# A change to a kernel

A Trainium2 kernel in Tile. Each change is traced through the code before it is run; then its result is given, and at the end why.

## The inputs

The reference program's inputs, by name, type and shape:

~~~text
x: float32 [6250, 48]
src: int32 [200000]
dst: int32 [200000]
edge_attr_16: float32 [200000, 16]
edge_attr_40: float32 [200000, 40]
edge_weight: float32 [200000]
node_type_119: int32 [6250]
node_vec: float32 [6250]
L0_gnn_Wq: float32 [4, 48, 48]
L0_gnn_gq: float32 [4, 48]
L0_gnn_bq: float32 [4, 48]
L0_gnn_Wk: float32 [4, 48, 48]
L0_gnn_gk: float32 [4, 48]
L0_gnn_bk: float32 [4, 48]
L0_gnn_Wm: float32 [4, 48, 48]
L0_gnn_Wu: float32 [4, 96, 48]
L0_gnn_go: float32 [4, 48]
L0_gnn_bo: float32 [4, 48]
L0_gnn_F1W: float32 [40, 48]
L0_gnn_F1b: float32 [48]
L0_gnn_F2W: float32 [48, 48]
L0_gnn_F2b: float32 [48]
L0_gnn_gn: float32 [48]
L0_gnn_bn: float32 [48]
L0_gnn_emb: float32 [119, 32]
L0_gnn_adapt: float32 [32, 32]
L1_gnn_W1: float32 [112, 128]
L1_gnn_b1: float32 [128]
L1_gnn_W2: float32 [128, 128]
L1_gnn_b2: float32 [128]
L1_gnn_W3: float32 [128, 48]
L1_gnn_b3: float32 [48]
~~~

## The kernel

This version passes the check below. Parts that the changes do not touch are left out, as marked.

~~~python
import math
from contextlib import ExitStack
import concourse.bass as bass
import concourse.tile as tile
from concourse import mybir
from concourse._compat import with_exitstack
from concourse.masks import make_identity
F32 = mybir.dt.float32
BF = mybir.dt.bfloat16
I32 = mybir.dt.int32
I16 = mybir.dt.int16
AF = mybir.ActivationFunctionType
OP = mybir.AluOpType
AX = mybir.AxisListType
PSUM = bass.MemoryType.PSUM
DRAM = bass.MemoryType.DRAM
P = 128
N, E, H = 6250, 200000, 48
NB = 49
NP = NB * P
J = 1564
EP = J * P
C = 40
CHUNKS = [(i * C, C) for i in range(38)] + [(1520, 24), (1544, 12), (1556, 8)]
CS = 16
GN = 10
RBF, EF, G, L, NEL = 40, 16, 32, 4, 119
HID = 128
CUT = 6.0
BIG = 1e30
ROUND = 12582912.0
def pj(t):
    return t.rearrange("(p j) w -> p j w", j=J)
def bp(t):
    return t.rearrange("(b p) w -> p b w", p=P)
@with_exitstack
def gnn_kernel(ctx: ExitStack, tc: tile.TileContext, A, out: bass.AP):
    nc = tc.nc
    V, S, T = nc.vector, nc.scalar, nc.tensor
    const = ctx.enter_context(tc.tile_pool(name="const", bufs=1))
    dram = ctx.enter_context(tc.tile_pool(name="dram", bufs=1, space=DRAM))
    edges_in = ExitStack()
    ends_pool = edges_in.enter_context(tc.tile_pool(name="ends", bufs=1))
    ends = {}
    for k, name in (("s", "src"), ("d", "dst")):
        ends[k] = ends_pool.tile([P, J], I32, name=f"ends_{k}")
        (nc.sync if k == "s" else nc.scalar).dma_start(ends[k], A[name].rearrange("(p j) -> p j", j=J))
    ew = ends_pool.tile([P, J], F32, name="ew")
    nc.sync.dma_start(ew, A["edge_weight"].rearrange("(p j) -> p j", j=J))
    Z = 23 * H
    zeros = ends_pool.tile([P, Z], F32, name="zeros")
    V.memset(zeros, 0.0)
    ident = const.tile([P, P], F32, name="ident")
# ... lines 54 to 62 stand in the diff
    ones_pp = const.tile([P, P], F32, name="ones_pp")
    V.memset(ones_pp, 1.0)
    node_i = const.tile([P, NB], I32, name="node_i")
    nc.gpsimd.iota(node_i, pattern=[[P, NB]], base=0, channel_multiplier=1)
    node_f = const.tile([P, NB], F32, name="node_f")
    V.tensor_copy(node_f, node_i)
    def row_of(name, src, w):
        t = const.tile([P, w], F32, name=name)
        nc.sync.dma_start(t, bass.AP(tensor=src.tensor, offset=src.offset, ap=[[0, P], [1, w]]))
        return t
    def copy_of(name, src):
        t = const.tile(list(src.shape), F32, name=name)
        nc.sync.dma_start(t, src)
        return t
    def column_of(name, src, w):
        t = const.tile([w, 1], F32, name=name)
        nc.sync.dma_start(t, src.rearrange("(w o) -> w o", o=1))
        return t
    x = const.tile([P, NB, H], F32, name="x")
    nc.sync.dma_start(x, bp(A["x"]))
# ... lines 83 to 89 stand in the diff
        return bass.AP(tensor=src.tensor, offset=src.offset, ap=[[0, P], [H, L], [1, H]])
    for i, n in enumerate("kq"):
        nc.sync.dma_start(wkq[:, :, i, :], A[f"L0_gnn_W{n}"].rearrange("l w o -> w l o"))
        for m, v in enumerate("gb"):
            nc.sync.dma_start(rows_kq[:, :, m, i, :], as_rows(A[f"L0_gnn_{v}{n}"]))
    for m, v in enumerate("gb"):
# ... lines 96 to 104 stand in the diff
    V.memset(f1w, 0.0)
    f1b = const.tile([2 * H, 1], F32, name="f1b")
    f2 = const.tile([2 * H + 3, 2, H], F32, name="f2")
    V.memset(f2, 0.0)
    for t in range(2):
        nc.sync.dma_start(f1w[t * RA:t * RA + RBF, t * H:(t + 1) * H], A["L0_gnn_F1W"])
        nc.sync.dma_start(f1w[t * RA + RBF:(t + 1) * RA, 2 * H + t:2 * H + t + 1], ones_pp[0:1, 0:1])
        nc.sync.dma_start(f1b[t * H:(t + 1) * H, :], A["L0_gnn_F1b"].rearrange("(w o) -> w o", o=1))
        nc.sync.dma_start(f2[t * H:(t + 1) * H, t, :], A["L0_gnn_F2W"])
        nc.sync.dma_start(f2[2 * H + t:2 * H + t + 1, t, :], ones_pp[0:1, 0:H])
        nc.sync.dma_start(f2[2 * H + 2:2 * H + 3, t, :], A["L0_gnn_F2b"].rearrange("(o w) -> o w", o=1))
    w1, w2, w3 = (copy_of(f"w{i}", A[f"L1_gnn_W{i}"]) for i in (1, 2, 3))
    b1, b2 = (column_of(f"b{i}", A[f"L1_gnn_b{i}"], HID) for i in (1, 2))
    W0 = H + G + 1
    WS, WD = 3 + RBF + W0, 3 + EF
    rows_a = dram.tile([EP, RA], F32, name="rows_a")
    seed = dram.tile([EP + NP, W0], F32, name="seed")
    JC = 40
    steps = dram.tile([P, JC], F32, name="steps")
    dst_steps = dram.tile([P * JC, JC], F32, name="dst_steps")
    rows = {k: dram.tile([EP, w], F32, name=f"rows_{k}") for k, w in (("s", WS), ("d", WD))}
    keyrow = dram.tile([J, P], I16, name="keyrow")
    lorow = dram.tile([J, P], BF, name="lorow")
    spread = {k: dram.tile([EP + NP, H], F32, name=f"spread_{k}") for k in "sd"}
    state0 = dram.tile([EP + 1, H + 1], F32, name="state0")
    state_a = dram.tile([EP + 1, H + 2], F32, name="state_a")
    state_h = dram.tile([EP + 1, H], F32, name="state_h")
    far0 = dram.tile([NP + P, H + 1], F32, name="far0")
    far_a = dram.tile([NP + P, H + 2], F32, name="far_a")
    far_h = dram.tile([NP + P, H], F32, name="far_h")
    tab0 = dram.tile([NP, W0], F32, name="tab0")
    tab_kv = dram.tile([NP, 2 * H + 1], F32, name="tab_kv")
    tab_q = dram.tile([NP, H], F32, name="tab_q")
# ... lines 138 to 146 left out
    em = ends_pool.tile([P, NB, H], F32, name="em")
    V.memset(em, 0.0)
    def cleared(table, queue, n=17):
        w = table.shape[1]
        i = Z // w
        while EP // P % i:
            i -= 1
        q = EP // P // i // n
        v = table[0:EP, :].rearrange("(c q p i) w -> p c q (i w)", c=n, q=q, i=i)
        for c in range(n):
            tc.keep_in_program_order(queue.dma_start(v[:, c], zeros[:, None, :i * w].to_broadcast([P, q, i * w])))
            yield
    lowest = ends_pool.tile([P, NB], F32, name="lowest")
    V.memset(lowest, -BIG)
    def no_far_sums():
        for far, st, w in ((far0, state0, H + 1), (far_a, state_a, H + 1), (far_h, state_h, H)):
            tc.keep_in_program_order(nc.sync.dma_start(far[0:NP, 0:w].rearrange("(p b) w -> p b w", b=NB),
                                                       zeros[:, None, :w].to_broadcast([P, NB, w])))
            nc.sync.dma_start(st[EP:EP + 1, 0:w], zeros[0:1, :w])
            yield
        nc.sync.dma_start(far_a[0:NP, H + 1:].rearrange("(p b) w -> p b w", b=NB), lowest[:, :, None])
        nc.sync.dma_start(state_a[EP:EP + 1, H + 1:], lowest[0:1, 0:1])
        yield
    def by_columns(pool, wid, w, name, cols=C, **kw):
        return pool.tile([P, cols, w], F32, name=name, **kw)[:, :wid, :]
    def by_features(pool, w, wid, name, cols=C, **kw):
        t = pool.tile([P, w, cols], F32, name=name, **kw)
        return t.rearrange("p f c -> p (f c)")[:, :w * wid].rearrange("p (f c) -> p f c", c=wid)
    def blocks(n=4, start=0, end=NB):
        for b0 in range(start, end, n):
            yield b0, min(n, end - b0)
    def turned(pool, psum, v, b0, nb, w, name, bufs, ps_bufs):
        ps = psum.tile([P, 4, P], F32, name="turn_ps", bufs=ps_bufs)
        for i in range(nb):
            tc.keep_in_program_order(T.transpose(ps[:w, i, :], v[:, b0 + i, :], ident))
        t = pool.tile([w, 4, P], F32, name=name, bufs=bufs)
        S.copy(t[:, :nb, :], ps[:w, :nb, :])
        return t
    def spread_rows(k, src, b0=0, nb=NB):
        for b in range(b0, b0 + nb):
            scatter(spread[k][:], start_at[k][:, b:b + 1], src[:, b - b0, :], f"spread_{k}")
    FG = 12
    def in_psum(psum, src, name):
        t = psum.tile([P, C], F32, name=name)[:, :src.shape[1]]
        S.copy(t, src)
        return t
    def factors(pool, name, fg=FG, cols=C):
# ... lines 194 to 196 left out
        def put(c, v):
# ... lines 198 to 202 left out
            S.copy(u[:, :, 1:], v[:, None, 1:].to_broadcast([P, fg, wid - 1]))
            return t
        return put
    def runs(psum, dst, fac, first, before_, w, put, fg=FG, cols=C):
        wid = dst.shape[2]
        flat = dst.rearrange("p f c -> p (f c)")
        for f0 in range(0, w, fg):
# ... lines 210 to 212 left out
            if before_ is not None:
                V.scalar_tensor_tensor(v[:, :n, 0], before_[:, f0:f0 + n], first, v[:, :n, 0],
                                       op0=OP.mult, op1=OP.add)
            V.tensor_tensor_scan(flat[:, f0 * wid:(f0 + n) * wid], fac[:, :n * wid],
                                 v.rearrange("p f c -> p (f c)")[:, :n * wid], 0.0, OP.mult, OP.add)
# ... lines 218 to 225 left out
    def copied(src):
        return lambda v, f0, n: S.copy(v, by_feature(src[:, :, f0:f0 + n]))
    cnt, start_at, end_at = {}, {}, {}
    for k in "sd":
        for d, name, dt in ((cnt, "cnt", F32), (start_at, "start_at", I32), (end_at, "end_at", I32)):
            d[k] = const.tile([P, NB], dt, name=f"{name}_{k}")
    AHEAD = 4
    NS = 4
    def one_hots(pool, rows_, lo, hi, j0, n, full):
        ol = pool.tile([P, full, P], BF, name="ol", bufs=2)[:, :n, :]
        V.tensor_tensor(ol, lo[:, j0:j0 + n, None].to_broadcast([P, n, P]),
                        rows_[:, None, :].to_broadcast([P, n, P]), op=OP.is_equal)
        oh = pool.tile([P, full, NB], BF, name="oh", bufs=2)[:, :n, :]
        V.tensor_tensor(oh, hi[:, j0:j0 + n, None].to_broadcast([P, n, NB]),
                        rows_[:, None, :NB].to_broadcast([P, n, NB]), op=OP.is_equal)
        return ol, oh
    def counted(pool, hist, rows_, lo, hi, ns, B):
        for j0 in range(0, J, B):
            n = min(B, J - j0)
            ol, oh = one_hots(pool, rows_, lo, hi, j0, n, B)
            for b in range(n):
                T.matmul(hist[:, b % ns, :NB], ol[:, b, :], oh[:, b, :],
                         start=(j0 + b < ns), stop=(j0 + b >= J - ns))
            yield
    def places(k, pool, psum, hist, ns, bases):
        of = pool.tile([P, ns, NB], F32, name="of")
# ... lines 252 to 257 left out
        T.matmul(earlier[:, :NB], before, n, start=True, stop=True)
# ... lines 259 to 261 left out
        T.matmul(total[:, :NB], ones_pp, n, start=True, stop=True)
# ... lines 263 to 265 left out
        V.tensor_tensor_scan(st, ones_pp[:, :NB], tot[:, :NB], 0.0, OP.mult, OP.add)
# ... lines 267 to 272 left out
    def run_ends(k, pool, st):
        f = pool.tile([P, 5, NB], F32, name="f")
        en, has, t, u, c = (f[:, i, :] for i in range(5))
        V.scalar_tensor_tensor(en, cnt[k], -1.0, st, op0=OP.add, op1=OP.add)
        V.tensor_scalar(has, cnt[k], 0.0, None, op0=OP.is_gt)
# ... lines 278 to 281 left out
        V.tensor_scalar(u, node_f, float(EP), None, op0=OP.add)
        choose(c, st, u, has)
        V.tensor_copy(start_at[k], c)
        V.memset(u, float(EP))
        choose(c, en, u, has)
        V.tensor_copy(end_at[k], c)
    def ranked(k, pool, big, psum, consts, lo, hi, key, keyrow, lorow, bases, pos):
        B = 8
        hs_ps = psum.tile([P, NS, NB], F32, name="hs_ps", bufs=1)
        T.matmul(hs_ps, ident, bases, start=True, stop=True)
        for j0 in range(0, J, B):
# ... lines 293 to 303 left out
            for b0 in range(0, n, NS):
                hs = big.tile([P, NS, NB], F32, name="hs")
                tc.keep_in_program_order(S.copy(hs, hs_ps[:, :, :NB]))
                for b in range(NS):
                    T.matmul(g[:, b0 + b, :], olt[:, b0 + b, :], hs[:, b, :], start=True, stop=True)
                for b in range(NS):
                    T.matmul(hs_ps[:, b, :NB], ol[:, b0 + b, :], oh[:, b0 + b, :], start=False, stop=True,
                             skip_group_check=True)
            up = big.tile([P, B], F32, name="up")[:, :n]
            same = big.tile([P, P], F32, name="same")
            for b in range(n):
                V.scalar_tensor_tensor(same, krow[:, b, :], key[:, j0 + b:j0 + b + 1], consts[:, 1],
                                       op0=OP.is_equal, op1=OP.mult, accum_out=up[:, b:b + 1])
            pick = big.tile([P, B, NB], F32, name="pick")[:, :n, :]
            V.tensor_mul(pick, oh, g)
            at = big.tile([P, B], F32, name="at")[:, :n]
            V.tensor_reduce(at, pick, AX.X, OP.add)
            V.tensor_add(pos[:, j0:j0 + n], at, up)
            yield
    def digits(pool, key, scratch):
        t = scratch.tile([P, J], I32, name="scratch")
        both = []
        for name, op, v in (("lo", OP.bitwise_and, P - 1), ("hi", OP.arith_shift_right, 7)):
# ... lines 327 to 329 left out
            both.append(d)
        return both
    def payload(pool, k, j0, attr, ends, ew):
        wid = min(CS, J - j0)
        s = slice(j0, j0 + wid)
        a = by_columns(pool, wid, attr.shape[1], f"a_{k}", CS)
        tc.keep_in_program_order(nc.sync.dma_start(a, pj(attr)[:, s, :]))
        r = by_columns(pool, wid, rows[k].shape[1], f"r_{k}", CS, bufs=3)
        tc.keep_in_program_order(S.copy(r[:, :, 3:3 + attr.shape[1]], a))
        S.copy(r[:, :, 0], ends[k][:, s])
        S.copy(r[:, :, 1], ends["d" if k == "s" else "s"][:, s])
        S.copy(r[:, :, 2], ew[:, s])
        return r
    def sort(k, attr, ends, ew, early=None, behind=None, more=None, beside=None):
        with tc.tile_pool(name=f"sort_{k}", bufs=1) as sp:
# ... lines 345 to 347 left out
            with tc.tile_pool(name=f"sort_hist_{k}", bufs=1) as hp, \
                    tc.tile_pool(name=f"sort_ps_{k}", bufs=1, space=PSUM) as psum:
                def as_rows():
                    for v, rows_ in ((key, keyrow), (lof, lorow)):
                        for j0 in range(0, J, P):
                            n = min(P, J - j0)
                            ps = psum.tile([P, P], F32, name="row_ps", bufs=1)
                            T.transpose(ps[:n, :], v[:, j0:j0 + n], ident)
                            t = hp.tile([P, P], rows_.dtype, name=f"row_{rows_.dtype}", bufs=4)
                            S.copy(t[:n, :], ps[:n, :])
# ... lines 358 to 361 left out
                V.tensor_copy(row_ps, row_i)
                lof = hp.tile([P, J], F32, name="lof")
                turn, first = as_rows(), early(sp, hp, psum) if early else iter(())
                for i, _ in enumerate(counted(hp, hist, row_ps, lo, hi, NS, 16)):
# ... lines 366 to 370 left out
                    next(first, None)
                for _ in (*turn, *first):
# ... lines 373 to 376 left out
            pos = sp.tile([P, J], I32, name="scratch")
            with tc.tile_pool(name=f"sort_io_{k}", bufs=2) as io, \
                    tc.tile_pool(name=f"rank_ps_{k}", bufs=1, space=PSUM) as psum, \
                    tc.tile_pool(name=f"rank_ps2_{k}", bufs=2, space=PSUM) as psum2:
                consts = psum.tile([P, 2, P], F32, name="consts")
                V.tensor_copy(consts[:, 0], row_i)
                V.tensor_scalar(consts[:, 1], rel_i, 0.0, None, op0=OP.is_lt)
# ... lines 384 to 390 left out
                for _ in range(AHEAD):
# ... lines 392 to 402 left out
                for _ in beside_:
                    pass
    fall_i = ends_pool.tile([P, 1], I32, name="fall_i")
    nsd = ends_pool.tile([P, J], F32, name="nsd")
    logm = const.tile([P, NB], F32, name="logm")
    t0 = ends_pool.tile([P, NB, W0], F32, name="t0")
    def shift(pool, by):
        t = pool.tile([P, P], F32, name=f"shift{by}", bufs=1)
        V.tensor_scalar(t, rel_i, float(-by), None, op0=OP.is_equal)
        return t
    def dst_order(pool, psum):
# ... lines 414 to 417 left out
        V.tensor_scalar(edge[:, 0:1], node_f[:, 0:1], float(P - 1), float(NP), op0=OP.is_equal, op1=OP.mult)
        V.tensor_scalar(edge[:, 1:2], node_f[:, 0:1], 0.0, -1.0, op0=OP.is_equal, op1=OP.mult)
        ps = psum.tile([P, P], F32, name="small_ps", bufs=1)
        T.matmul(ps[:, 0:1], shift(pool, 1), ends_of[:, 0:1], start=True, stop=True)
        T.matmul(ps[:, 1:2], shift(pool, -1), ends_of[:, 1:2], start=True, stop=True)
# ... lines 423 to 427 left out
        V.tensor_reduce(fall, nsd, AX.X, OP.max)
        ps = psum.tile([P, P], F32, name="small_ps", bufs=1)
        T.matmul(ps[:, 0:1], ones_pp, fall, start=True, stop=True)
# ... lines 431 to 434 left out
        V.tensor_scalar(nsd, nsd, fall, None, op0=OP.mult)
    def dst_runs(pool, psum):
# ... lines 437 to 443 left out
        ps = psum.tile([P, P], F32, name="small_ps", bufs=1)
        T.transpose(ps, df[:, 0:1].to_broadcast([P, P]), ident)
# ... lines 446 to 448 left out
        for b0 in range(0, NB, 7):
            t = pool.tile([P, 7, P], BF, name="less")
            V.tensor_tensor(t, firsts[:, None, :].to_broadcast([P, 7, P]),
                            node_f[:, b0:b0 + 7, None].to_broadcast([P, 7, P]), op=OP.is_lt)
            V.tensor_reduce(n[:, 0, b0:b0 + 7], t, AX.X, OP.add)
        at = pool.tile([P, NB], I32, name="at")
        got = pool.tile([P, NB, JC], F32, name="got")
        def below(i, table):
            V.tensor_scalar(n[:, i - 1], n[:, i - 1], -1.0, 0.0, op0=OP.add, op1=OP.max)
            if i == 2:
                V.scalar_tensor_tensor(n[:, 1], n[:, 0], float(JC), n[:, 1], op0=OP.mult, op1=OP.add)
            V.tensor_copy(at, n[:, i - 1])
            for b in range(NB):
                gather(got[:, b, :], table[:], at[:, b:b + 1])
            yield
            tc.keep_in_program_order(
                V.tensor_tensor(got, got, node_f[:, :, None].to_broadcast([P, NB, JC]), op=OP.is_lt))
            V.tensor_reduce(n[:, i], got, AX.X, OP.add)
# ... lines 467 to 469 left out
        V.memset(st[:, NB:], float(EP))
        V.scalar_tensor_tensor(st[:, :NB], n[:, 1], float(JC), n[:, 2], op0=OP.mult, op1=OP.add)
        V.scalar_tensor_tensor(st[:, :NB], n[:, 0], float(J - JC * JC), st[:, :NB], op0=OP.mult, op1=OP.add)
        ps = psum.tile([P, P], F32, name="small_ps", bufs=1)
        T.matmul(ps[:, :NB], shift(pool, 1), st[:, :NB], start=True, stop=False)
        T.matmul(ps[:, :NB], shift(pool, 1 - P), st[:, 1:], start=False, stop=True)
        V.tensor_sub(cnt["d"], ps[:, :NB], st[:, :NB])
        run_ends("d", pool, st[:, :NB])
    def node_table(pool, psum):
        V.tensor_mul(t0[:, :, 0:H], x, mult[:, :, None].to_broadcast([P, NB, H]))
        S.copy(t0[:, :, W0 - 1], mult)
        both = pool.tile([NEL, 2, G], F32, name="both")
        nc.sync.dma_start(both[:, 0], A["L0_gnn_emb"])
        ps = psum.tile([P, P], F32, name="small_ps", bufs=1)
        T.transpose(ps[:G, :NEL], both[:, 0], ident[:NEL, :NEL])
        turned_ = pool.tile([G, NEL], F32, name="emb_t")
        S.copy(turned_, ps[:G, :NEL])
        ps = psum.tile([P, P], F32, name="small_ps", bufs=1)
        T.matmul(ps[:NEL, :G], turned_, adapt, start=True, stop=True)
        S.copy(both[:, 1], ps[:NEL, :G])
        types = A["node_type_119"]
        for b0 in range(0, NB, 7):
            yield
            z = pool.tile([P, 7, P], I32, name="types", bufs=2)
            nc.sync.dma_start(z, bass.AP(tensor=types.tensor, offset=types.offset + b0 * P, ap=[[0, P], [1, 7 * P]]))
            is_type = pool.tile([P, 7, P], F32, name="is_type", bufs=2)
            V.tensor_scalar(is_type, z, node_f[:, 0:1], None, op0=OP.is_equal)
            ps = psum.tile([P, 7, 2, G], F32, name="emb_ps", bufs=1)
            for i in range(7):
                T.matmul(ps[:, i], is_type[:NEL, i, :], both, start=True, stop=True)
            S.copy(em[:, b0:b0 + 7, 0:G], ps[:, :, 0])
            S.copy(t0[:, b0:b0 + 7, H:H + G], ps[:, :, 1])
# ... lines 502 to 519 stand in the diff
        next(search)
        for _ in cleared(seed, nc.sync):
            pass
        yield
        dst_order(hp, psum)
        for _ in range(22):
            yield
        next(search)
        yield from node_table(hp, psum)
        for _ in range(18):
            yield
        next(search, None)
        for b in range(NB):
            scatter(seed[:], start_at["d"][:, b:b + 1], t0[:, b, :], "seed")
        weight_products(psum)
    def whole_seed():
        unsorted = nc.values_load(fall_i[0:1, 0:1], min_val=0, max_val=P)
        with tc.If(unsorted > 0), tc.tile_pool(name="whole_seed", bufs=2) as pool:
            for j0 in range(0, J, CS):
                t = by_columns(pool, min(CS, J - j0), W0, "t", CS)
                for j in range(t.shape[1]):
                    gather(t[:, j, :], tab0[:], ends["d"][:, j0 + j:j0 + j + 1])
                nc.sync.dma_start(pj(seed[0:EP, :])[:, j0:j0 + t.shape[1], :], t)
    SG = 27
    def expanded(pool, psum):
        fac = factors(pool, "fac", SG, CS)
        first = pool.tile([P, 1, W0], F32, name="first", bufs=1)
        gather(first[:, 0, :], tab0[:], ends["d"][:, 0:1])
        before = [first[:, 0, :]]
        def rest(j0, r):
            wid = r.shape[1]
            t = by_columns(pool, wid, W0, "seeds", CS)
            tc.keep_in_program_order(nc.sync.dma_start(t, pj(seed[0:EP, :])[:, j0:j0 + wid, :]))
            fac_, x0 = fac(j0 // CS, nsd[:, j0:j0 + wid]), 3 + RBF
            for f0 in range(0, W0, SG):
# ... lines 555 to 557 left out
                S.copy(r[:, :, x0 + f0:x0 + f0 + SG], by_column(f))
            before[0] = r[:, wid - 1, x0:]
        return rest
    def beside(pool):
        def clear():
            yield from cleared(spread["s"], nc.sync)
            yield from no_far_sums()
            yield from cleared(spread["d"], nc.sync)
        zero = clear()
        for i in range(-(-J // 8)):
            if 8 * i % CS == 0:
                r = payload(pool, "d", 8 * i, A["edge_attr_16"], ends, ew)
                nc.scalar.dma_start(pj(rows["d"][:])[:, 8 * i:8 * i + r.shape[1], :], r)
            if i % 5 == 4:
                next(zero, None)
            if i == 120:
                spread_rows("s", em)
            yield
    sort("s", A["edge_attr_40"], ends, ew, early, whole_seed, expanded, beside)
    unsorted = nc.values_load(fall_i[0:1, 0:1], min_val=0, max_val=P)
    with tc.If(unsorted > 0):
        sort("d", A["edge_attr_16"], ends, ew)
    edges_in.close()
    node = ctx.enter_context(tc.tile_pool(name="node", bufs=1))
    def numbers(name, g):
        return node.tile([P, 2 * GN], F32, name=name)[:, :g]
    def scratch(n):
        return node.tile([P, GN, H], F32, name="scratch", bufs=2)[:, :n, :]
    def layernorm(v, n):
        m = numbers("ln_m", n)
        V.tensor_reduce(m, v, AX.X, OP.add)
        V.tensor_scalar(m, m, 1.0 / H, None, op0=OP.mult)
        V.tensor_tensor(v, v, m[:, :, None].to_broadcast([P, n, H]), op=OP.subtract)
        sq = scratch(n)
        S.activation(sq, v, AF.Square)
        var = numbers("ln_var", n)
        V.tensor_reduce(var, sq, AX.X, OP.add)
        r = rsqrt_var(var, n)
        V.tensor_mul(v, v, r[:, :, None].to_broadcast([P, n, H]))
    def rsqrt_var(var, g):
        V.tensor_scalar(var, var, 1.0 / H, 1e-5, op0=OP.mult, op1=OP.add)
        return rsqrt(numbers("rs_r", g), numbers("rs_t", g), var)
    def rsqrt(r, t, var):
# ... lines 601 to 604 left out
        V.tensor_scalar(t, t, -0.5, 1.5, op0=OP.mult, op1=OP.add)
        V.tensor_mul(r, r, t)
        return r
    def affine(v, n, g, b):
        V.tensor_mul(v, v, g[:, None, :].to_broadcast([P, n, H]))
        V.tensor_add(v, v, b[:, None, :].to_broadcast([P, n, H]))
    def between(k, state, far_tab, w, *steps):
        own, far = (node.tile([P, NB * (H + 2)], F32, name=name)[:, :NB * w].rearrange("p (b w) -> p b w", w=w)
                    for name in ("own", "far"))
        for b in range(NB):
            if b == GN // 2:
# ... lines 616 to 620 left out
        groups = list(blocks(GN))
# ... lines 622 to 627 left out
    rd2 = const.tile([P, NB], F32, name="rd2")
    rd3 = const.tile([P, NB], F32, name="rd3")
    rcd = const.tile([P, NB], F32, name="rcd")
    def per_node(v, b0, n):
        return v[:, b0:b0 + n, None].to_broadcast([P, n, H])
    def degrees():
        d, t = (node.tile([P, NB], F32, name=f"deg{i}") for i in range(2))
        for rd, op in ((rd2, OP.max), (rd3, OP.add)):
# ... lines 636 to 640 left out
    ns = const.tile([P, J], F32, name="ns")
    other = const.tile([P, J], I32, name="other")
    seg0 = const.tile([P, 1], I32, name="seg0")
    far_at = const.tile([P, 1], I32, name="far_at")
    cont = const.tile([P, P], F32, name="cont")
    thru = const.tile([P, P], F32, name="thru")
    def segments_begin(k, pool):
        prev = pool.tile([P, 1], F32, name="seg_prev", bufs=1)
        V.memset(prev, -1.0)
        nc.sync.dma_start(prev[1:P, :], pj(rows[k][:])[0:P - 1, J - 1, 0:1])
        f = pool.tile([P, 1], F32, name="seg_first", bufs=1)
        nc.sync.dma_start(f, pj(rows[k][:])[:, 0, 0:1])
# ... lines 653 to 659 left out
    def segments_end(k, pool, psum, f, last):
        nxt = pool.tile([P, 1], F32, name="seg_next", bufs=1)
        V.memset(nxt, -1.0)
        nc.sync.dma_start(nxt[0:P - 1, :], pj(rows[k][:])[1:P, 0, 0:1])
        V.tensor_tensor(nxt, nxt, f, op=OP.not_equal)
        V.tensor_mul(nxt, nxt, ns[:, 0:1])
        none = pool.tile([P, 1], F32, name="seg_none", bufs=1)
        V.tensor_scalar(none, node_f[:, 0:1], float(NP), None, op0=OP.add)
# ... lines 668 to 673 left out
        V.tensor_tensor(t, f, last, op=OP.is_equal)
        V.tensor_mul(t, t, ns[:, 0:1])
        for dst, v in ((cont, ns[:, 0:1]), (thru, t)):
            ps = psum.tile([P, P], F32, name="cy_ps", bufs=1)
            T.transpose(ps, v.to_broadcast([P, P]), ident)
# ... lines 679 to 685 left out
    carried = const.tile([P, H + 2], F32, name="carried")
    def carries(pool, psum, last, w, softmax):
        ps = psum.tile([P, P], F32, name="cy_ps", bufs=1)
        T.transpose(ps[:w, :], last[:, :w], ident)
# ... lines 690 to 694 left out
        if softmax:
            ps_m = psum.tile([P, P], F32, name="cy_ps", bufs=1)
            T.transpose(ps_m, last[:, w:w + 1].to_broadcast([P, P]), ident)
# ... lines 698 to 700 left out
            V.tensor_scalar(pen, thru[:w, :], BIG, -BIG, op0=OP.mult, op1=OP.add)
            mrun = pool.tile([w, P + 1], F32, name="cy_mrun", bufs=1)
            V.memset(mrun[:, 0:1], -BIG)
            V.tensor_tensor_scan(mrun[:, 1:], pen, mt, -BIG, OP.add, OP.max)
# ... lines 705 to 712 left out
            V.tensor_tensor_scan(run[:, 1:], a, vt, 0.0, OP.mult, OP.add)
            m = pool.tile([w, P], F32, name="cy_mi", bufs=1)
            V.tensor_scalar(pen, cont[:w, :], BIG, -BIG, op0=OP.mult, op1=OP.add)
# ... lines 716 to 718 left out
            T.transpose(ps_b[:, :w], m, ident[:w, :w])
            V.tensor_copy(cin[:, w:w + 1], ps_b[:, 0:1])
        else:
            V.tensor_tensor_scan(run[:, 1:], thru[:w, :], vt, 0.0, OP.mult, OP.add)
        V.tensor_mul(vt, run[:, :P], cont[:w, :])
        ps_v = psum.tile([P, P], F32, name="cy_ps", bufs=1)
        T.transpose(ps_v[:, :w], vt, ident[:w, :w])
        V.tensor_copy(cin[:, :w], ps_v[:, :w])
    def first_rows(pool, table, name):
        t = pool.tile([P, H], F32, name=name, bufs=1)
        gather(t, table[:], seg0[:, 0:1])
        return t
    h = const.tile([P, NB, H], F32, name="h")
    V.tensor_scalar(logm, mult, 1.0, None, op0=OP.max)
    S.activation(logm, logm, AF.Ln)
    def gated_sums(ep, psum):
# ... lines 735 to 739 left out
        before = {"q": first_rows(ep, tab_q, "first"), "s": None, "prev": prev}
        X0 = 3 + RBF
        def begun(c):
            c0, wid = CHUNKS[c]
            s = slice(c0, c0 + wid)
            r = by_columns(ep, wid, WS, "r")
            nc.sync.dma_start(r, pj(rows["s"][:])[:, s, :])
            q = by_columns(ep, wid, H, "q")
            nc.sync.dma_start(q, pj(spread["s"][0:EP, :])[:, s, :])
            before["prev"] = segments_chunk(c0, wid, r, before["prev"])
            ra = by_columns(ep, wid, RA, "ra")
            S.copy(ra[:, :, 0:RBF], r[:, :, 3:X0])
            fac, first = factor(c, ns[:, s]), ns[:, c0:c0 + 1]
            kept[c] = r, ra, fac, first
            yield
            u = ep.tile([P, C], F32, name="u")[:, :wid]
            V.tensor_scalar(u, r[:, :, 2], 1.0 / (2.0 * CUT), None, op0=OP.mult)
            n = ep.tile([P, C], F32, name="n", bufs=1)[:, :wid]
            V.tensor_scalar(n, u, ROUND, None, op0=OP.add)
            V.tensor_scalar(n, n, -ROUND, None, op0=OP.add)
# ... lines 760 to 762 left out
            V.tensor_scalar(u, u, -1.0, 1.0, op0=OP.mult, op1=OP.add)
            V.scalar_tensor_tensor(u, r[:, :, 2], CUT, u, op0=OP.is_lt, op1=OP.mult)
            nc.gpsimd.tensor_tensor(r[:, :, X0:X0 + H], r[:, :, X0:X0 + H], u[:, :, None].to_broadcast([P, wid, H]),
                                    op=OP.mult)
            yield
            qf = by_features(ep, G, wid, "qf", bufs=1)
            runs(psum, qf, fac, first, before["q"], G, copied(q))
# ... lines 770 to 773 left out
            V.tensor_reduce(ra[:, :, RBF], q[:, :, :G], AX.X, OP.add)
            nc.scalar.dma_start(pj(rows_a[:])[:, s, :], ra)
        kept = {}
        for _ in begun(0):
            pass
        for c, (c0, wid) in enumerate(CHUNKS):
            s = slice(c0, c0 + wid)
            r, ra, fac, first = kept.pop(c)
# ... lines 782 to 784 left out
            S.copy(v[:, H, :], r[:, :, WS - 1])
            def pairs(i):
                return 4 * i, min(4, wid // 2 - 4 * i)
            def turn(i, _):
                k0, n = pairs(i)
                ps = psum.tile([2 * RA, 4, P], F32, name="ps_t")[:, :n]
                for k in range(n):
                    T.transpose(ps[:, k, :], two[:, k0 + k, :], ident)
                at = ep.tile([2 * RA, 4, P], F32, name="at")[:, :n]
                S.copy(at, ps)
                next(ahead, None)
                return at
            def hidden(i, at):
                n = pairs(i)[1]
                ps = psum.tile([2 * H + 2, 4, P], F32, name="ps_1")[:, :n]
                T.matmul(ps, f1w, at, start=True, stop=True)
# ... lines 801 to 804 left out
            def outer(i, hi):
                k0, n = pairs(i)
                ps = psum.tile([P, 4, 2, H], F32, name="ps_2")[:, :n]
                for k in range(n):
                    T.matmul(ps[:, k], hi[:, k, :], f2, start=True, stop=True)
# ... lines 810 to 812 left out
            for _ in ahead:
                pass
            if before["s"] is not None:
                V.scalar_tensor_tensor(v[:, :, 0], before["s"], first, v[:, :, 0], op0=OP.mult, op1=OP.add)
            sf = by_features(ep, H + 1, wid, "sf", bufs=1)
            flat, values = (t.rearrange("p f c -> p (f c)") for t in (sf, v))
            for f0 in range(0, H + 1, FG):
                j = slice(f0 * wid, min(f0 + FG, H + 1) * wid)
                V.tensor_tensor_scan(flat[:, j], fac[:, :j.stop - j.start], values[:, j], 0.0, OP.mult, OP.add)
            before["s"] = kept_last(ep, sf, "last_s")
            st = by_columns(ep, wid, H + 1, "st", bufs=1)
            S.copy(st, by_column(sf))
            nc.scalar.dma_start(pj(state0[0:EP, :])[:, s, :], st)
        return f, before["prev"], before["s"]
    with tc.tile_pool(name="e0", bufs=2) as ep:
        with tc.tile_pool(name="e0_ps", bufs=2, space=PSUM) as psum:
            f, last, sums = gated_sums(ep, psum)
        with tc.tile_pool(name="e0_ps2", bufs=1, space=PSUM) as psum:
            segments_end("s", ep, psum, f, last)
            carries(ep, psum, sums, H + 1, 0)
    def first_h(own, far, b0, n, _):
        v = h[:, b0:b0 + n, :]
        V.tensor_add(own, own, far)
        tot = numbers("tot", n)
        V.tensor_scalar(tot, own[:, :, H], 1e-8, None, op0=OP.max)
        V.reciprocal(tot, tot)
        V.tensor_mul(v, own[:, :, 0:H], tot[:, :, None].to_broadcast([P, n, H]))
        V.tensor_add(v, v, x[:, b0:b0 + n, :])
        layernorm(v, n)
        affine(v, n, gn, bn)
    def weighed(own, far, b0, n, _):
        top, e = numbers("top", n), node.tile([P, 2, GN], F32, name="e")[:, :, :n]
        V.tensor_max(top, own[:, :, H + 1], far[:, :, H + 1])
        d = node.tile([P, 2, GN], F32, name="d")[:, :, :n]
        for i, v in enumerate((own, far)):
            V.tensor_sub(e[:, i], v[:, :, H + 1], top)
        S.activation(e, e, AF.Exp)
        for i, v in enumerate((own, far)):
            V.tensor_mul(d[:, i], v[:, :, H], e[:, i])
        V.scalar_tensor_tensor(d[:, 0], d[:, 0], 1e-10, d[:, 1], op0=OP.add, op1=OP.add)
        V.reciprocal(d[:, 0], d[:, 0])
        V.tensor_mul(e, e, d[:, 0:1].to_broadcast([P, 2, n]))
# ... lines 855 to 884 stand in the diff
                    T.matmul(ps[i // KB][:, i % KB], ht[:, i - q0, :], wkq[:, l], start=True, stop=True)
            return ps
        return step
    def keys(l):
        def step(own, far, b0, n, ps):
# ... lines 890 to 901 stand in the diff
            V.tensor_add(q, kq[:, :, 1], rows_kq[:, l, 1, 1:2].to_broadcast([P, n, H]))
            S.copy(kv[:, :, H], logm[:, b0:b0 + n])
# ... lines 904 to 910 stand in the diff
        V.tensor_add(v, v, h[:, b0:b0 + n, :])
        layernorm(v, n)
        nc.sync.dma_start(bp(tab_x[:])[:, b0:b0 + n, :], v)
        spread_rows("d", v, b0, n)
    with tc.tile_pool(name="n1_ps", bufs=1, space=PSUM) as psum:
        between("s", state0, far0, H + 1, first_h, products(0, psum), keys(0))
    KC = 10
    def attention(l):
        with tc.tile_pool(name=f"e{l}", bufs=2) as ep, \
                tc.tile_pool(name=f"e{l}_ps", bufs=1, space=PSUM) as psum, \
                tc.tile_pool(name=f"e{l}_ps2", bufs=2, space=PSUM) as psum2:
# ... lines 922 to 938 stand in the diff
                for j0 in range(0, wid, KC):
                    j1 = min(j0 + KC, wid)
                    ka = psum2.tile([P, KC, H], F32, name="ka")[:, :j1 - j0, :]
                    T.matmul(ka, ident, t[:, j0:j1, 0:H], start=True, stop=False)
                    T.matmul(ka[:, :, 0:RBF], tenth, r[:, j0:j1, 0:RBF], start=False, stop=True)
                    V.tensor_mul(q[:, j0:j1, :], by_column(qf)[:, j0:j1, :], ka)
                sc = ep.tile([P, C], F32, name="sc")[:, :wid]
                V.tensor_reduce(sc, q, AX.X, OP.add)
                V.tensor_add(sc, sc, t[:, :, H])
                now, ago = m[:, c0 + 1:c0 + wid + 1], m[:, c0:c0 + wid]
                pen = ep.tile([P, C], F32, name="pen")[:, :wid]
                V.tensor_scalar(pen, ns[:, s], BIG, -BIG, op0=OP.mult, op1=OP.add)
                V.tensor_tensor_scan(now, pen, sc, m[:, c0:c0 + 1], OP.add, OP.max)
                V.tensor_sub(sc, sc, now)
                es = psum2.tile([P, C], F32, name="es")[:, :wid]
                S.activation(es, sc, AF.Exp)
                a = ep.tile([P, C], F32, name="a")[:, :wid]
                V.tensor_sub(a, ago, now)
                V.tensor_mul(a, a, ns[:, s])
                S.activation(a, a, AF.Exp)
                V.tensor_mul(a, a, ns[:, s])
                def weighted_values(v, f0, n, t=t, es=es):
                    if f0 == H:
                        S.copy(v, es[:, None, :])
                    else:
                        V.tensor_mul(v, by_feature(t[:, :, H + 1 + f0:H + 1 + f0 + n]),
                                     es[:, None, :].to_broadcast([P, n, wid]))
                sf = by_features(ep, H + 1, wid, "sf", bufs=1)
                runs(psum2, sf, decay(c, a), a[:, 0:1], before_s, H + 1, weighted_values)
                before_s = kept_last(ep, sf, "last_s")
                st = by_columns(ep, wid, H + 2, "st", bufs=1)
                S.copy(st[:, :, 0:H + 1], by_column(sf))
                S.copy(st[:, :, H + 1], now)
                nc.scalar.dma_start(pj(state_a[0:EP, :])[:, s, :], st)
            last = ep.tile([P, H + 2], F32, name="last", bufs=1)
            S.copy(last[:, 0:H + 1], before_s)
            S.copy(last[:, H + 1:], m[:, J:J + 1])
            carries(ep, psum, last, H + 1, 1)
        with tc.tile_pool(name=f"u{l}_ps", bufs=1, space=PSUM) as psum:
            more = (products(l + 1, psum), keys(l + 1)) if l + 1 < L else (first_x,)
# ... lines 979 to 984 stand in the diff
        prev, f = segments_begin("d", ep)
        factor = factors(ep, "fac")
        before_q = first_rows(ep, tab_x, "first")
        before_s = None
        for c, (c0, wid) in enumerate(CHUNKS):
            s = slice(c0, c0 + wid)
            r = by_columns(ep, wid, WD, "r")
            nc.sync.dma_start(r, pj(rows["d"][:])[:, s, :])
            q = by_columns(ep, wid, H, "q")
            nc.sync.dma_start(q, pj(spread["d"][0:EP, :])[:, s, :])
            prev = segments_chunk(c0, wid, r, prev)
            S.copy(dw[:, s], r[:, :, 2])
            t = by_columns(ep, wid, W, "t")
            for j in range(wid):
                gather(t[:, j, 0:H], tab_x[:], other[:, c0 + j:c0 + j + 1])
            fac, first = factor(c, ns[:, s]), ns[:, c0:c0 + 1]
            qf = by_features(ep, H, wid, "qf", bufs=1)
            runs(psum2, qf, fac, first, before_q, H, copied(q))
            before_q = kept_last(ep, qf, "last_q")
            S.copy(t[:, :, H:2 * H], by_column(qf))
            S.copy(t[:, :, 2 * H:], r[:, :, 3:])
            msg = by_columns(ep, wid, H, "msg", bufs=1)
            def turn(i, _):
                ps = psum.tile([W, 4, P], F32, name="ps_t")
                for k in range(4):
                    T.transpose(ps[:, k, :], t[:, 4 * i + k, :], ident)
                at = ep.tile([W, 4, P], F32, name="at")
                S.copy(at, ps)
                return at
            def first_layer(i, at):
                ps = psum.tile([HID, 4, P], F32, name="ps_1")
                T.matmul(ps, w1, at, start=True, stop=True)
                h1 = ep.tile([HID, 4, P], F32, name="h1")
                S.activation(h1, ps, AF.Relu, bias=b1)
                return h1
            def second_layer(i, h1):
                ps = psum.tile([HID, 4, P], F32, name="ps_1")
                T.matmul(ps, w2, h1, start=True, stop=True)
                h2 = ep.tile([HID, 4, P], F32, name="h2")
                V.tensor_scalar(h2, ps, b2, 0.0, op0=OP.add, op1=OP.max)
                return h2
            def third_layer(i, h2):
                ps = psum1.tile([P, 4, H], F32, name="ps_3")
                for k in range(4):
                    T.matmul(ps[:, k, :], h2[:, k, :], w3, start=True, stop=True)
# ... lines 1030 to 1032 left out
            runs(psum2, sf, fac, first, before_s, H, copied(msg))
            before_s = kept_last(ep, sf, "last_s")
            st = by_columns(ep, wid, H, "st", bufs=1)
            S.copy(st, by_column(sf))
            nc.scalar.dma_start(pj(state_h[0:EP, :])[:, s, :], st)
        lastf = ep.tile([P, 1], F32, name="lastf", bufs=1)
        V.tensor_copy(lastf, prev)
        return f, lastf, before_s
    with tc.tile_pool(name="e9", bufs=2) as ep:
        with tc.tile_pool(name="e9_ps", bufs=2, space=PSUM) as psum, \
                tc.tile_pool(name="e9_ps1", bufs=1, space=PSUM) as psum1, \
                tc.tile_pool(name="e9_ps2", bufs=2, space=PSUM) as psum2:
            f, lastf, sums = edge_mlp(ep, psum, psum1, psum2)
        with tc.tile_pool(name="e9_ps3", bufs=1, space=PSUM) as psum:
            segments_end("d", ep, psum, f, lastf)
            carries(ep, psum, sums, H, 0)
    def behind_mlp(own, far, b0, n, _):
# ... lines 1050 to 1052 left out
        V.tensor_mul(t, per_node(cnt["d"], b0, n), b3[:, None, :].to_broadcast([P, n, H]))
# ... lines 1054 to 1058 left out
    def behind_second(own, far, b0, n, _):
# ... lines 1060 to 1064 left out
    def scaled(rd):
        def step(own, far, b0, n, _):
# ... lines 1067 to 1069 left out
    def behind_third(own, far, b0, n, _):
# ... lines 1071 to 1083 left out
    def weighted(n, weights):
        with tc.tile_pool(name=f"g{n}", bufs=2) as ep, \
                tc.tile_pool(name=f"g{n}_ps", bufs=1, space=PSUM) as psum, \
                tc.tile_pool(name=f"g{n}_ps2", bufs=2, space=PSUM) as psum2:
            factor = factors(ep, "fac")
            before_s = None
            for c, (c0, wid) in enumerate(CHUNKS):
                s = slice(c0, c0 + wid)
                t = by_columns(ep, wid, H, "t", bufs=3)
# ... lines 1093 to 1095 left out
                if weights is not None:
                    w_ps = in_psum(psum2, weights[:, s], "w_ps")
                    def put(v, f0, n, t=t, w_ps=w_ps):
                        V.tensor_mul(v, by_feature(t[:, :, f0:f0 + n]), w_ps[:, None, :].to_broadcast([P, n, wid]))
                sf = by_features(ep, H, wid, "sf", bufs=1)
                runs(psum2, sf, factor(c, ns[:, s]), ns[:, c0:c0 + 1], before_s, H, put)
                before_s = kept_last(ep, sf, "last_s")
                st = by_columns(ep, wid, H, "st")
                S.copy(st, by_column(sf))
                nc.scalar.dma_start(pj(state_h[0:EP, :])[:, s, :], st)
            carries(ep, psum, before_s, H, 0)
# ... lines 1107 to 1114 left out
def kernel(**inputs):
# ... lines 1116 to 1123 left out
    for name in _INS:
        a = _np.ascontiguousarray(inputs[name])
        if name in ("src", "dst"):
            a = padded(a, EP, N)
        elif name.startswith("edge_"):
            a = padded(a, EP, 0)
# ... lines 1130 to 1133 left out
        elif name == "node_vec":
            a = _np.ascontiguousarray(padded(a, NP, 0).reshape(NB, P).T)
# ... lines 1136 to 1142 left out
~~~

## The check

Each version is built for the chip and then run in the instruction-level simulator with its race detector on. The run must end, and the outputs must be finite and agree with the reference within bounds. A version can fail by a data race, a semaphore race, a deadlock, NaN or inf, wrong values, a read of memory that it has not written, or a refusal by the build. The simulator fills memory that was never written with NaN and refuses most reads of bytes that still belong to an earlier tile. Tile gives a tile its slot at its first write; tiles of one tag take their slots in the order in which the code first writes them, while other ready work may be reordered; a deadlock over slots is found when the kernel is built.

## Change 1, to the kernel above

~~~diff
--- before.py
+++ after.py
@@ -54,9 +54,9 @@
     make_identity(nc, ident)
     tenth = const.tile([P, P], F32, name="tenth")
     V.tensor_scalar(tenth, ident, 0.1, None, op0=OP.mult)
-    row_i = const.tile([P, P], I32, name="row_i")
+    row_i = ends_pool.tile([P, P], I32, name="row_i")
     nc.gpsimd.iota(row_i, pattern=[[1, P]], base=0, channel_multiplier=0)
-    rel_i = const.tile([P, P], I32, name="rel_i")
+    rel_i = ends_pool.tile([P, P], I32, name="rel_i")
     nc.gpsimd.iota(rel_i, pattern=[[1, P]], base=0, channel_multiplier=-1)
     before = const.tile([P, P], F32, name="before")
     V.tensor_scalar(before, rel_i, 0.0, None, op0=OP.is_gt)
@@ -83,7 +83,7 @@
     mult = const.tile([P, NB], F32, name="mult")
     nc.sync.dma_start(mult, A["node_vec"])
     adapt = copy_of("adapt", A["L0_gnn_adapt"])
-    wkq = const.tile([H, L, 2, H], F32, name="wkq")
+    wkq = const.tile([H, L, 3, H], F32, name="wkq")
     rows_kq = const.tile([P, L, 2, 2, H], F32, name="rows_kq")
     rows_o = const.tile([P, L, 2, H], F32, name="rows_o")
     def as_rows(src):
@@ -96,9 +96,10 @@
         nc.sync.dma_start(rows_o[:, :, m, :], as_rows(A[f"L0_gnn_{v}o"]))
     wm = const.tile([H, L, H], F32, name="wm")
     nc.sync.dma_start(wm, A["L0_gnn_Wm"].rearrange("l w o -> w l o"))
-    wu = const.tile([H, L, 2, H], F32, name="wu")
+    wu = const.tile([H, L, H], F32, name="wu")
     for t in range(2):
-        nc.sync.dma_start(wu[:, :, t, :], A["L0_gnn_Wu"][:, t * H:(t + 1) * H, :].rearrange("l w o -> w l o"))
+        nc.sync.dma_start(wu if t else wkq[:, :, 2, :],
+                          A["L0_gnn_Wu"][:, t * H:(t + 1) * H, :].rearrange("l w o -> w l o"))
     gn, bn, b3 = (row_of(n[-2:], A[n], H) for n in ("L0_gnn_gn", "L0_gnn_bn", "L1_gnn_b3"))
     RA = RBF + 1
     f1w = const.tile([2 * RA, 2 * H + 2], F32, name="f1w")
@@ -502,18 +503,17 @@
         nc.scalar.dma_start(bp(tab0[:]), t0)
         nc.scalar.dma_start(bp(tab_q[:]), em)
     def weight_products(psum):
-        mean = const.tile([H, L * 2], F32, name="mean")
-        V.tensor_reduce(mean, wkq.rearrange("w l i o -> w (l i) o"), AX.X, OP.add)
+        mean, kq = const.tile([H, L, 2], F32, name="mean"), wkq[:, :, 0:2, :]
+        V.tensor_reduce(mean, kq, AX.X, OP.add)
         V.tensor_scalar(mean, mean, 1.0 / H, None, op0=OP.mult)
-        V.tensor_sub(wkq.rearrange("w l i o -> w (l i) o"), wkq.rearrange("w l i o -> w (l i) o"),
-                     mean[:, :, None].to_broadcast([H, L * 2, H]))
+        V.tensor_sub(kq, kq, mean[:, :, :, None].to_broadcast([H, L, 2, H]))
         for l in range(L):
             ps = psum.tile([P, P], F32, name="small_ps", bufs=1)
             T.transpose(ps[:H, :H], wm[:, l, :], ident[:H, :H])
             V.tensor_copy(wm[:, l, :], ps[:H, :H])
             ps = psum.tile([P, P], F32, name="small_ps", bufs=1)
-            T.matmul(ps[:H, :H], wm[:, l, :], wu[:, l, 1, :], start=True, stop=True)
-            V.tensor_copy(wu[:, l, 1, :], ps[:H, :H])
+            T.matmul(ps[:H, :H], wm[:, l, :], wu[:, l, :], start=True, stop=True)
+            V.tensor_copy(wu[:, l, :], ps[:H, :H])
     def early(pool, hp, psum):
         yield
         search = dst_runs(hp, psum)
@@ -855,30 +855,31 @@
         for i, v in enumerate((own, far)):
             V.tensor_mul(v[:, :, 0:H], v[:, :, 0:H], e[:, i, :, None].to_broadcast([P, n, H]))
         V.tensor_add(own[:, :, 0:H], own[:, :, 0:H], far[:, :, 0:H])
+    layer0 = ExitStack()
+    zh = layer0.enter_context(tc.tile_pool(name="layer0", bufs=1)).tile([P, NB, H], F32, name="zh")
     def update(l, psum):
         def step(own, far, b0, n, _):
             pz = psum.tile([P, GN, H], F32, name="z_ps", bufs=2)[:, :n, :]
             for q0, nb in blocks(4, 0, n):
-                ht = turned(node, psum, h, b0 + q0, nb, H, "turned", 4, 3)
                 at = turned(node, psum, own[:, :, 0:H], q0, nb, H, "turned", 4, 3)
                 for i in range(nb):
-                    T.matmul(pz[:, q0 + i, :], ht[:, i, :], wu[:, l, 0, :], start=True, stop=False)
-                    T.matmul(pz[:, q0 + i, :], at[:, i, :], wu[:, l, 1, :], start=False, stop=True)
+                    T.matmul(pz[:, q0 + i, :], at[:, i, :], wu[:, l, :], start=True, stop=True)
             return pz
         return step
     def next_h(l):
         def step(own, far, b0, n, pz):
             z, v = scratch(n), h[:, b0:b0 + n, :]
-            S.copy(z, pz)
-            V.scalar_tensor_tensor(z, pz, 0.01, z, op0=OP.mult, op1=OP.max)
+            V.tensor_add(z, pz, zh[:, b0:b0 + n, :])
+            V.scalar_tensor_tensor(z, z, 0.01, z, op0=OP.mult, op1=OP.max)
             V.tensor_add(v, v, z)
             layernorm(v, n)
             affine(v, n, rows_o[:, l, 0, :], rows_o[:, l, 1, :])
         return step
-    KB = 5
+    KB = 3
+    late = []
     def products(l, psum):
         def step(own, far, b0, n, _):
-            ps = [psum.tile([P, KB, 2, H], F32, name="kq_ps", bufs=2)[:, :nb] for _, nb in blocks(KB, 0, n)]
+            ps = [psum.tile([P, KB, 3, H], F32, name="kq_ps", bufs=2)[:, :nb] for _, nb in blocks(KB, 0, n)]
             for q0, nb in blocks(4, 0, n):
                 ht = turned(node, psum, h, b0 + q0, nb, H, "turned", 4, 3)
                 for i in range(q0, q0 + nb):
@@ -890,12 +891,13 @@
             kq = node.tile([P, GN, 2, H], F32, name="kq", bufs=2)[:, :n]
             parts = [(kq[:, q0:q0 + nb], ps[q0 // KB], q0, nb) for q0, nb in blocks(KB, 0, n)]
             for t, p, q0, nb in parts:
-                S.activation(t, p, AF.Square)
+                S.activation(t, p[:, :, 0:2], AF.Square)
+                S.copy(zh[:, b0 + q0:b0 + q0 + nb, :], p[:, :, 2])
             var = numbers("kq_var", 2 * n)
             V.tensor_reduce(var, kq.rearrange("p b t w -> p (b t) w"), AX.X, OP.add)
             r = rsqrt_var(var, 2 * n).rearrange("p (b t) -> p b t", t=2)
             for t, p, q0, nb in parts:
-                V.tensor_mul(t, p, r[:, q0:q0 + nb, :, None].to_broadcast([P, nb, 2, H]))
+                V.tensor_mul(t, p[:, :, 0:2], r[:, q0:q0 + nb, :, None].to_broadcast([P, nb, 2, H]))
             V.tensor_mul(kq, kq, rows_kq[:, l, 0:1].to_broadcast([P, n, 2, H]))
             kv, q = node.tile([P, GN, 2 * H + 1], F32, name="kv")[:, :n], own[:, :, 0:H]
             V.tensor_add(kv[:, :, 0:H], kq[:, :, 0], rows_kq[:, l, 1, 0:1].to_broadcast([P, n, H]))
@@ -904,7 +906,10 @@
             S.copy(kv[:, :, H + 1:], h[:, b0:b0 + n, :])
             nc.sync.dma_start(bp(tab_kv[:])[:, b0:b0 + n, :], kv)
             nc.sync.dma_start(bp(tab_q[:])[:, b0:b0 + n, :], q)
-            spread_rows("s", q, b0, n)
+            if b0 + n < NB:
+                spread_rows("s", q, b0, n)
+            else:
+                late.append(lambda: spread_rows("s", q, b0, n))
         return step
     def first_x(own, far, b0, n, _):
         v = x[:, b0:b0 + n, :]
@@ -922,17 +927,19 @@
             m = ep.tile([P, J + 1], F32, name="m", bufs=1)
             V.memset(m[:, 0:1], -BIG)
             factor, decay = factors(ep, "fac"), factors(ep, "dec")
-            before_q = first_rows(ep, tab_q, "first")
-            before_s = None
+            before_q = before_s = None
             for c, (c0, wid) in enumerate(CHUNKS):
                 s = slice(c0, c0 + wid)
                 r = by_columns(ep, wid, RA, "r")
                 nc.sync.dma_start(r, pj(rows_a[:])[:, s, :])
-                q = by_columns(ep, wid, H, "q")
-                nc.sync.dma_start(q, pj(spread["s"][0:EP, :])[:, s, :])
                 t = by_columns(ep, wid, 2 * H + 1, "t")
                 for j in range(wid):
                     gather(t[:, j, :], tab_kv[:], other[:, c0 + j:c0 + j + 1])
+                if c == 0:
+                    late.pop()()
+                    before_q = first_rows(ep, tab_q, "first")
+                q = by_columns(ep, wid, H, "q")
+                nc.sync.dma_start(q, pj(spread["s"][0:EP, :])[:, s, :])
                 qf = by_features(ep, H, wid, "qf", bufs=1)
                 runs(psum2, qf, factor(c, ns[:, s]), ns[:, c0:c0 + 1], before_q, H, copied(q))
                 before_q = kept_last(ep, qf, "last_q")
@@ -979,6 +986,7 @@
             between("s", state_a, far_a, H + 2, weighed, update(l, psum), next_h(l), *more)
     for l in range(L):
         attention(l)
+    layer0.close()
     dw = const.tile([P, J], F32, name="dw")
     def edge_mlp(ep, psum, psum1, psum2):
         W = 2 * H + EF
~~~

### Trace

1. The diff, in its order.
 - `row_i` and `rel_i` move from `const` to `ends_pool`; 512 bytes each per partition.
 - `wkq` grows from `[H, L, 2, H]` to `[H, L, 3, H]`; `wu` shrinks to `[H, L, H]`. The two `L0_gnn_Wu` loads go to `wkq[:, :, 2, :]` (t = 0) and `wu` (t = 1).
 - `weight_products` works on `kq = wkq[:, :, 0:2, :]` with a `[H, L, 2]` mean; the Wm product goes to `wu[:, l, :]`.
 - A new pool `layer0` holds `zh`, `[P, NB, H]`, 9408 bytes, closed after the attention loop.
 - `update` drops the h transposes and one matmul; `next_h` adds `zh` to `pz`.
 - `KB` goes from 5 to 3; `kq_ps` becomes `[P, KB, 3, H]`, still `bufs=2`. `keys` reads parts 0:2 and copies part 2 to `zh`.
 - The last group's `spread_rows("s", ...)` is deferred through `late` and popped in `attention` at c == 0, after the first gathers. `q` and `before_q` move after it.

2. `row_i`, `rel_i`. Is either read after `edges_in.close()`? The printed readers are `V.tensor_copy(row_ps, row_i)`, `consts` in `sort`, `shift` (called by `dst_order` and `dst_runs`) and `before`. Both `sort` calls stand above `edges_in.close()`. `before` itself remains in `const`. Closed for the printed lines.

3. Weights. `wkq[:, :, i, :]` with i = 0, 1 holds Wk and Wq, and index 2 holds the upper half of Wu. Is the third part accidentally centred? `kq = wkq[:, :, 0:2, :]` excludes it. The mean is `[48, 4, 2]`, the reduction runs over the innermost axis, and the broadcast is `[H, L, 2, H]`, matching `kq`. The matmul reads `wu[:, l, :]`, loaded with t = 1, as slot 1 did before. Closed by these slices.

4. Algebra of `zh`. Old z was h·Wu0 + a·(Wm Wu1). Now `products(l)` computes h·`wkq[:, l]` with 144 columns, of which columns 96:144 are h·Wu0 of layer l. Does `update(l)` need the same h? `between(..., weighed, update(l), next_h(l), *more)` changes `h` in `next_h(l)`, and only then does `products(l + 1)` see the new h. So at `next_h(l)` the `zh` rows are those of the unchanged h and layer l. `keys(l + 1)` rewrites the group's rows after `next_h(l)` read them, an order tracked on one tile. `keys(0)` writes all 49 blocks first. At l = 3 `more` is `first_x`, so `zh` is not rewritten. Closed.

5. Operands. `V.tensor_add(z, pz, zh[...])` has one PSUM and one SBUF input; the Trainium skill's PSUM page permits at most one tensor input from PSUM on VectorE. The next instruction reads only `z`, in place and element for element. `S.copy(zh[...], p[:, :, 2])` is ScalarE reading PSUM, which is allowed. `kq_ps` takes 3·3·48·4 = 1728 bytes, inside one 2048-byte bank, and each matmul writes 144 columns. With KB = 5 the size would be 2880 bytes, which explains KB = 3. Legal.

6. Slots of `kq_ps`. How many tiles does one call of `products(l, psum)` open, and how many slots exist? The line is `ps = [psum.tile([P, KB, 3, H], F32, name="kq_ps", bufs=2)[:, :nb] for _, nb in blocks(KB, 0, n)]`. Groups come from `blocks(GN)`: n = 10, 10, 10, 10, 9.
 - Old, KB = 5, n = 10: blocks (0,5), (5,5), two tiles in two slots. For n = 9: (0,5), (5,4), two tiles.
 - New, KB = 3, n = 10: blocks (0,3), (3,3), (6,3), (9,1), four tiles K0..K3. For n = 9: three tiles.
 Two slots remain for four tiles.

7. Can K0 be released before K2 is first written? The first group, b0 = 0, by hand:
 - q0 = 0, nb = 4: i = 0, 1, 2 write `ps[0][:, 0..2]`, so K0 takes slot 0; i = 3 writes `ps[1][:, 0]`, so K1 takes slot 1.
 - q0 = 4, nb = 4: i = 4, 5 write K1; i = 6 writes `ps[2][:, 0]`, the first write of K2. It needs a slot freed by K0.
 - K0's readers are all in `keys`: `S.activation(t, p[:, :, 0:2], AF.Square)`, `S.copy(zh...)`, and last `V.tensor_mul(t, p[:, :, 0:2], r[:, q0:q0 + nb, :, None]...)`.
 A release waits for all accessors of the tile, so K0 stays held until that `tensor_mul`.

8. Does that `tensor_mul` need K2? It reads `r`, from `rsqrt_var(var, 2 * n)`. `var` comes from `V.tensor_reduce(var, kq.rearrange("p b t w -> p (b t) w"), AX.X, OP.add)`, one instruction over all 10 blocks of `kq`. Blocks 6 to 8 of `kq` are written by the Square that reads K2, and block 9 by the one that reads K3. The chain is therefore:
 matmul i = 6 into K2 → slot of K0 → `tensor_mul` on K0 → `r` → `var` → Square of K2 → matmul i = 6 into K2.
 That is a closed cycle. K1 cannot supply the slot either: its own `tensor_mul` reads the same `r`.

9. Could reordering or another reading of the loop open the cycle? All links are data dependencies or slot dependencies, so moving ready work changes nothing. `between` is partly left out, but no placement of the steps removes the chain: even with `keys` directly behind `products`, `tensor_mul` on K0 still needs `var` over K2. The last group, n = 9, has K0..K2 in two slots and the same cycle. It is first met in `between("s", state0, far0, H + 1, first_h, products(0, psum), keys(0))`.

10. PSUM banks: the tag still has two one-bank slots, so the bank count is unchanged from two `kq_ps` slots of `[P, 5, 2, H]` (1920 bytes). No over-allocation arises there, and it confirms that only two slots exist.

11. SBUF. During attention the growth is 9408 (`zh`) − 1024 (moved iotas), with `wkq` +768 and `wu` −768 cancelling: 8384 bytes. The complete total depends on left-out tiles in `factors`, `carries` and `kept_last`. Printed tiles bring the sum near the 208 KiB usable size, so a refusal for space is possible but cannot be established. The sort phase is unchanged in bytes.

12. `late`. Is the closure bound properly? `q`, `b0`, `n` are locals of one `step` call. For n = 9, b0 = 40, `b0 + n < NB` is 49 < 49, false, so exactly one lambda is appended per `keys(l)`, and each `attention(l)` pops one at c == 0. `q` is a view of `own`, whose next writing is in the following `between`. The deferred scatter precedes the load of `spread["s"]` in code. `first_rows` reads `tab_q`, written earlier. Closed.

13. Weighing. The weight algebra, the `zh` lifetime and the deferred scatter hold. The slot cycle on `kq_ps` is certain on every schedule and stands in the first node pass. A space refusal is only possible. The forecast is that the scheduler finds a deadlock over `kq_ps` slots while building.

Verdict before the run: it deadlocks (chance of passing: 3 in 100).

### Result

The version deadlocked.

~~~text
DeadlockException: Deadlock detected!
Tile pen_48869 (needed by I-48870, InstTensorScalarPtr from kernel.py::957) is waiting for a slot of tag 'pen' (without tag= or offset=, a tile's tag is its name) of pool 'e0' (bufs=2); all of that tag's slots are held by pen_48468, pen_48666.
Tile r_48705 (needed by I-48706, InstDMACopy from kernel.py::934) is waiting for a slot of tag 'r' (without tag= or offset=, a tile's tag is its name) of pool 'e0' (bufs=2); all of that tag's slots are held by r_48273, r_48502.
Tile kq_ps_47712 (needed by I-47734, InstMatmult from kernel.py::886) is waiting for a slot of tag 'kq_ps' (without tag= or offset=, a tile's tag is its name) of pool 'n1_ps' (bufs=2); all of that tag's slots are held by kq_ps_47710, kq_ps_47711.
Tile ln_var_47997 (needed by I-47998, InstTensorReduce from kernel.py::594) is waiting for a slot of tag 'ln_var' (without tag= or offset=, a tile's tag is its name) of pool 'node' (bufs=1); all of that tag's slots are held by ln_var_47876.
If the tiles on a line above must be live at the same time, raise bufs= for their tag or give some of them another tag.
  line 1147, in kernel: with tile.TileContext(nc) as tc:
~~~

## Trying a fix

Steps 6 to 8 found this fault. The message's `kq_ps` line is their K2: `kq_ps_47712`, wanted by the matmul at line 886 in `n1_ps`, with both slots held by `kq_ps_47710` and `kq_ps_47711`, K0 and K1. A full group needs four slots within eight banks.

~~~diff
--- before.py
+++ after.py
@@ -862,5 +862,5 @@
             pz = psum.tile([P, GN, H], F32, name="z_ps", bufs=2)[:, :n, :]
             for q0, nb in blocks(4, 0, n):
-                at = turned(node, psum, own[:, :, 0:H], q0, nb, H, "turned", 4, 3)
+                at = turned(node, psum, own[:, :, 0:H], q0, nb, H, "turned", 4, 2)
                 for i in range(nb):
                     T.matmul(pz[:, q0 + i, :], at[:, i, :], wu[:, l, :], start=True, stop=True)
@@ -880,7 +880,7 @@
     def products(l, psum):
         def step(own, far, b0, n, _):
-            ps = [psum.tile([P, KB, 3, H], F32, name="kq_ps", bufs=2)[:, :nb] for _, nb in blocks(KB, 0, n)]
+            ps = [psum.tile([P, KB, 3, H], F32, name="kq_ps", bufs=4)[:, :nb] for _, nb in blocks(KB, 0, n)]
             for q0, nb in blocks(4, 0, n):
-                ht = turned(node, psum, h, b0 + q0, nb, H, "turned", 4, 3)
+                ht = turned(node, psum, h, b0 + q0, nb, H, "turned", 4, 2)
                 for i in range(q0, q0 + nb):
                     T.matmul(ps[i // KB][:, i % KB], ht[:, i - q0, :], wkq[:, l], start=True, stop=True)
~~~

Four slots hold every `kq_ps` tile of a group, so `var` completes without an early release. In `u{l}_ps` the printed tags come to 4 `kq_ps`, 2 `z_ps` and 2 `turn_ps`, exactly eight banks; `n1_ps` needs six. Each `turn_ps` tile is freed by its own `S.copy`, so two suffice. SBUF is unchanged by the patch. The main remaining risk is a space refusal in attention, where `zh` adds 9408 bytes, or another fault behind this one. Chance of passing: 78 in 100.

The patched version passed the check.

The run confirms that four `kq_ps` slots end the deadlock and that the forecast's space refusal does not occur; the patched version was not run on a chip. The patch cures the fault for the check and keeps the whole change. It gives up the third `turn_ps` slot in `update` and `products`. Neither hunk was tested alone. No other printed place needs mending.

## Why change 1 failed

A tile's slot is free only after its last reader, so tiles that are all read again after one reduction over all of them must all have slots at once. Here `V.tensor_reduce` over all of `kq` stands before the last read of every `kq_ps` tile, and `KB = 3` raises the tiles of a full group above the slots. In the passing kernel `KB = 5` gave two tiles for two slots.

On a chip. The build stops while the instructions are being ordered, so no program exists and nothing reaches a chip.

The trace in hindsight. The forecast of a deadlock over `kq_ps` was right, and steps 6 to 8 decided it. Recounted and standing: 1728 bytes per tile, 144 columns, four tiles at n = 10 and three at n = 9. Step 11 shows no sum behind "Printed tiles bring the sum near the 208 KiB usable size". Its growth of 8384 bytes recounts correctly. The patched version keeps that growth and was built, so the doubt about space is settled. Its pass also agrees with the closures in steps 3, 4 and 12. Steps 2 and 9 lean in part on left-out lines of `sort` and `between`.

To carry over. When a block size shrinks, recount how many tiles of a tag one step opens against its `bufs`, and check whether a reduction over all of them stands before the last read of the first. Then add up the PSUM banks that the raised `bufs` needs.
